# A change to a kernel

A Trainium2 kernel in Tile for eight cores. Each change is traced through the code before it is run; then its result is given, and at the end why.

## The inputs

From the reference program:

~~~python
kernel_name = 'mk_decoder_postln_d1_seqx_r8_509149'
~~~

The reference program's inputs, by name, type and shape, before any split over the cores:

~~~text
x: bfloat16 [4, 256, 256]
ctx_2048: bfloat16 [4, 256, 256]
mask_BxSxS2_ff0: bfloat16 [4, 256, 256]
L0_attn_Wqkv: bfloat16 [256, 2560]
L0_attn_Wo: bfloat16 [2048, 256]
L0_xattn_wq: bfloat16 [256, 256]
L0_xattn_bq: bfloat16 [256]
L0_xattn_wk: bfloat16 [256, 256]
L0_xattn_bk: bfloat16 [256]
L0_xattn_wv: bfloat16 [256, 256]
L0_xattn_bv: bfloat16 [256]
L0_xattn_wo: bfloat16 [256, 256]
L0_xattn_bo: bfloat16 [256]
L0_ffn_Wr: bfloat16 [16, 256]
L0_ffn_br: bfloat16 [16]
L0_ffn_W1: bfloat16 [1024, 256]
L0_ffn_W2: bfloat16 [256, 1024]
~~~

## The kernel

This version passes the check below.

~~~python
import numpy as np
import concourse.bass as bass
import concourse.tile as tile
from concourse import mybir
F32 = mybir.dt.float32
BF = mybir.dt.bfloat16
FH = mybir.dt.float16
ALU = mybir.AluOpType
ACTF = mybir.ActivationFunctionType
AX = mybir.AxisListType
MAGIC = 1536.0
NEG = -1.0e30
ORDER = ((3, 256), (0, 64), (1, 128), (2, 192))
def input_shard_spec():
    return {
        "x": (("core_a", "core_b"), None, None),
        "ctx_2048": (("core_a", "core_b"), None, None),
        "mask_BxSxS2_ff0": (("core_a", "core_b"), None, None),
    }
def _tables():
    d = 128
    inv = 1.0 / (10000.0 ** (np.arange(0, d, 2, dtype=np.float32) / d))
    ang = np.outer(np.arange(256, dtype=np.float32), inv).astype(np.float32)
    cos = np.concatenate([np.cos(ang), np.cos(ang)], axis=1).T
    sin = np.concatenate([np.sin(ang), np.sin(ang)], axis=1).T
    sgn = np.where(np.arange(128) < 64, 1.0, -1.0)[:, None].astype(np.float32)
    neg = -60000.0
    blobs = []
    for h in range(2):
        pos = 2 * np.arange(128) + h
        ms = []
        for b, n in ORDER:
            m = np.where(np.arange(n)[None, :] <= pos[b * 32:b * 32 + 32, None], 0.0, neg)
            ms.append(np.concatenate([m] * 4, axis=0))
        blobs.append(np.concatenate(ms, axis=1))
    tabh = np.stack(blobs).astype(np.float16)
    he = np.zeros((128, 2), np.float32)
    for i in range(128):
        he[i, (i // 16) % 2] = 1.0
    tabc = np.concatenate([cos, -sin * sgn, np.eye(128), he], axis=1).astype(np.float16)
    e16 = np.zeros((16, 1024), np.float16)
    for f in range(1024):
        e16[f // 64, f] = 1.0
    return np.ascontiguousarray(tabh), np.ascontiguousarray(tabc), e16
def kernel(tc, ins, outs):
    nc = tc.nc
    out = outs[0]
    tabh_np, tabc_np, e16_np = _tables()
    tabh_d = nc.inline_tensor(tabh_np, name="tabh")
    tabc_d = nc.inline_tensor(tabc_np, name="tabc")
    e16_d = nc.inline_tensor(e16_np, name="e16")
    x_d, ctx_d, mask_d = ins["x"], ins["ctx_2048"], ins["mask_BxSxS2_ff0"]
    with (
        tc.sbuf_pool(name="w", bufs=1) as wp,
        tc.sbuf_pool(name="r", bufs=4) as rp,
        tc.psum_pool(name="ps", bufs=1) as pp,
    ):
        cnt = [0]
        def W(shape, dt=FH, name=None):
            cnt[0] += 1
            return wp.tile(shape, dt, name=f"{name or 't'}_{cnt[0]}")
        NB = {"s": 3, "tp": 2, "mm": 2, "y": 1}
        class Pinned:
            def __init__(self, eng):
                self.eng = eng
            def __getattr__(self, name):
                f = getattr(self.eng, name)
                def call(*a, **k):
                    r = f(*a, **k)
                    tc.keep_in_program_order(r)
                    return r
                return call
        pe_, act, dve, pool = Pinned(nc.tensor), Pinned(nc.scalar), Pinned(nc.vector), Pinned(nc.gpsimd)
        def PS(tag, shape, dt=F32):
            cnt[0] += 1
            return pp.tile(shape, dt, name=f"{tag}_{cnt[0]}", tag=tag, bufs=NB[tag])
        cuts = (0, 16, 48, 80, 112, 128)
        evt = [W([128, 8, 256], BF, name=f"every{i}") for i in range(5)]
        evs = [evt[i][cuts[i]:cuts[i + 1]] for i in range(5)]
        wqkv_d = ins["L0_attn_Wqkv"].rearrange("(t p) n -> p t n", p=128)
        wqkv = W([128, 2, 2560], BF, name="wqkv")
        xT = W([128, 2, 256], BF, name="xT")
        nc.sync.dma_start_transpose(out=xT[:], in_=x_d[0, :, :])
        nc.scalar.dma_start(out=wqkv[:, :, 2048:2304], in_=wqkv_d[:, :, 2048:2304])
        tabc = W([128, tabc_np.shape[1]], name="tabc")
        nc.scalar.dma_start(out=tabc[:], in_=tabc_d[:, :])
        cosk, sink = tabc[:, 0:256], tabc[:, 256:512]
        ident = tabc[:, 512:640]
        nc.scalar.dma_start(out=wqkv[:, :, 0:512], in_=wqkv_d[:, :, 0:512])
        pid = nc.sync.partition_id()
        h = pid % 2
        cmask = W([128, 640], name="tabh")
        nc.sync.dma_start(out=cmask[:], in_=tabh_d[bass.ds(h, 1), :, :].rearrange("o p n -> p (o n)"))
        nc.scalar.dma_start(out=wqkv[:, :, 512:1024], in_=wqkv_d[:, :, 512:1024])
        nc.scalar.dma_start(out=wqkv[:, :, 2304:2560], in_=wqkv_d[:, :, 2304:2560])
        nc.sync.dma_start(out=wqkv[:, :, 1024:2048], in_=wqkv_d[:, :, 1024:2048])
        wo_a = W([128, 16, 256], BF, name="woa")
        nc.sync.dma_start(out=wo_a[:], in_=ins["L0_attn_Wo"].rearrange("(h p) n -> p h n", p=128))
        ctxT = W([128, 2, 256], BF, name="ctxT")
        wkT = W([128, 2, 256], BF, name="wkT")
        wvT = W([128, 2, 256], BF, name="wvT")
        w1T = W([128, 2, 1024], BF, name="w1T")
        w2T = W([128, 8, 256], BF, name="w2T")
        wrT = W([128, 2, 16], BF, name="wrT")
        nc.sync.dma_start_transpose(out=wrT[:], in_=ins["L0_ffn_Wr"][:, :])
        nc.sync.dma_start_transpose(out=ctxT[:], in_=ctx_d[0, :, :])
        nc.sync.dma_start_transpose(out=wkT[:], in_=ins["L0_xattn_wk"][:, :])
        nc.sync.dma_start_transpose(out=wvT[:], in_=ins["L0_xattn_wv"][:, :])
        nc.sync.dma_start_transpose(out=w1T[:], in_=ins["L0_ffn_W1"][:, :])
        nc.sync.dma_start_transpose(out=w2T[:], in_=ins["L0_ffn_W2"][:, :])
        maskt = W([128, 256], BF, name="maskt")
        nc.sync.dma_start(out=maskt[:].unsqueeze(1), in_=mask_d[0].rearrange("(i two) c -> i two c", two=2)[:, bass.ds(h, 1), :])
        peb = [W([128, 384], name="pe") for _ in range(4)]
        for p in range(4):
            pool.memset(peb[p][:], 0.0)
        wqn = W([128, 2, 256], BF, name="wqn")
        won = W([128, 2, 256], BF, name="won")
        bqk = W([128, 2, 2], BF, name="bqk")
        brow = W([1, 528], BF, name="brow")
        e16 = W([16, 1024], name="e16")
        pool.dma_start(out=wqn[:], in_=ins["L0_xattn_wq"].rearrange("(t p) n -> p t n", p=128))
        nc.sync.dma_start(out=bqk[:, 0, :], in_=ins["L0_xattn_bq"].rearrange("(t p) -> p t", p=128))
        nc.sync.dma_start(out=bqk[:, 1, :], in_=ins["L0_xattn_bk"].rearrange("(t p) -> p t", p=128))
        nc.sync.dma_start(out=won[:], in_=ins["L0_xattn_wo"].rearrange("(t p) n -> p t n", p=128))
        nc.sync.dma_start(out=brow[:, 0:256], in_=ins["L0_xattn_bv"].rearrange("(o n) -> o n", o=1))
        nc.sync.dma_start(out=brow[:, 256:512], in_=ins["L0_xattn_bo"].rearrange("(o n) -> o n", o=1))
        nc.sync.dma_start(out=brow[:, 512:528], in_=ins["L0_ffn_br"].rearrange("(o n) -> o n", o=1))
        nc.sync.dma_start(out=e16[:], in_=e16_d[:, :])
        ones = W([1, 128], name="ones")
        dve.memset(ones[:], 1.0)
        mhalf = W([128, 1], F32, name="mhalf")
        dve.memset(mhalf[:], -0.5)
        lnsts = W([128, 3, 9], F32, name="lnsts")
        dve.memset(lnsts[:], 0.0)
        dve.memset(lnsts[:, :, 8:9], 256 * 1e-5)
        scr = W([128, 1], F32, name="scr")
        act.activation(scr[:], mhalf[:], ACTF.Tanh)
        wz = W([128, 512], name="wz")
        dve.memset(wz[:], 0.0)
        def warm(n, rhs, lhs):
            wps = PS("mm", [128, 512])
            for _ in range(n):
                pe_.matmul(wps[:], lhsT=lhs, rhs=rhs, start=True, stop=True)
        warm(5, wz[:], wz[:, 0:128])
        def fill(n, ps, cols=512):
            for _ in range(n):
                pe_.matmul(ps[:, 0:cols], lhsT=wz[:, 0:128], rhs=wz[:, 0:cols], start=True, stop=True)
        vpid = nc.vector.partition_id()
        vh = vpid % 2
        xoT = W([128, 2, 128], BF, name="xoT")
        dve.tensor_copy(xoT[:].unsqueeze(2), xT[:].rearrange("p t (i two) -> p t two i", two=2)[:, :, bass.ds(vh, 1), :])
        csq = W([128, 2, 128], name="csq")
        tv = tabc[:, 0:512].rearrange("p (m i two) -> p m two i", m=2, two=2)
        dve.tensor_copy(csq[:, 0].unsqueeze(1), tv[:, 0, bass.ds(vh, 1), :])
        dve.tensor_scalar(csq[:, 1].unsqueeze(1), tv[:, 1, bass.ds(vh, 1), :], -1.0, None, ALU.mult)
        cosq, sinq = csq[:, 0], csq[:, 1]
        def k_mm(g):
            kp = PS("mm", [128, 2, 256])
            lo = 2048 + g * 128
            for t in range(2):
                pe_.matmul(kp[:, 0, :], lhsT=wqkv[:, t, lo:lo + 128], rhs=xT[:, t, :], start=(t == 0), stop=(t == 1))
            for s in range(2):
                for t in range(2):
                    pe_.matmul(kp[s * 64:s * 64 + 64, 1, :], lhsT=wqkv[:, t, lo + 64 - s * 64:lo + 128 - s * 64],
                               rhs=xT[:, t, :], start=(t == 0), stop=(t == 1))
            return kp
        kr = W([128, 2, 2, 256], name="kr")
        cs = tabc[:, 0:512].rearrange("p (m n) -> p m n", m=2)
        def k_rope(src, g):
            kt = W([128, 2, 256], name=f"kt{g}")
            dve.tensor_tensor(kt[:], src, cs, ALU.mult)
            return kt
        def k_add(eng, kt, g):
            eng.tensor_tensor(kr[:, 0, g], kt[:, 0], kt[:, 1], ALU.add)
            eng.tensor_tensor(kr[0:64, 1, g], kt[64:128, 0], kt[64:128, 1], ALU.add)
            eng.tensor_tensor(kr[64:128, 1, g], kt[0:64, 0], kt[0:64, 1], ALU.add)
        kp0 = k_mm(0)
        k_add(dve, k_rope(kp0[:], 0), 0)
        def wq_scale(wn, am=None):
            if am is None:
                am = W([128, 2], F32, name="wam")
                dve.tensor_reduce(am[:], wn[:], AX.X, ALU.max, apply_absolute_value=True)
            sc = W([128, 2], F32, name="wsc")
            dve.tensor_scalar(sc[:], am[:], 1.0 / 127.0, 1e-8, ALU.mult, ALU.max)
            iv = W([128, 2], F32, name="wiv")
            dve.reciprocal(iv[:], sc[:])
            return sc, iv
        def wq_clip(eng, wn, iv):
            a = W([128, 2, 256], name="wqa")
            b = W([128, 2, 256], name="wqb")
            for i in range(2):
                eng.tensor_scalar(a[:, i], wn[:, i], iv[:, i:i + 1], MAGIC, ALU.mult, ALU.add)
            for i in range(2):
                eng.tensor_scalar(b[:, i], a[:, i], MAGIC - 127.0, MAGIC + 127.0, ALU.max, ALU.min)
            return b
        qa = W([128, 4, 16, 32], name="qa")
        qb = W([128, 4, 16, 32], name="qb")
        cq = cosq.rearrange("p (b t) -> p b t", b=4).unsqueeze(1).to_broadcast([128, 4, 4, 32])
        sq = sinq.rearrange("p (b t) -> p b t", b=4).unsqueeze(1).to_broadcast([128, 4, 4, 32])
        def q_mm(c, tag):
            qps = PS(tag, [128, 4, 128])
            for j in range(4):
                hd = c * 4 + j
                for t in range(2):
                    pe_.matmul(qps[:, j, :], lhsT=wqkv[:, t, hd * 128:(hd + 1) * 128], rhs=xoT[:, t, :],
                               start=(t == 0), stop=(t == 1))
            return qps
        def q_evac(qps, c):
            qsb = W([128, 4, 128], name=f"qsb{c}")
            act.copy(qsb[:], qps[:])
            return qsb
        def q_rope(qsb, c):
            srcv = qsb[:].rearrange("p h (b t) -> p h b t", b=4)
            for q, tab in ((qa, cq), (qb, sq)):
                (pool if q is qb and c >= 1 else dve).tensor_tensor(q[:, :, c * 4:(c + 1) * 4, :].rearrange("p b h t -> p h b t"), srcv, tab, ALU.mult)
        q0 = q_mm(0, "s")
        qs0 = q_evac(q0, 0)
        q_rope(qs0, 0)
        q1 = q_mm(1, "s")
        qs1 = q_evac(q1, 1)
        kp1 = k_mm(1)
        q_rope(qs1, 1)
        kc1 = W([128, 2, 256], name="kc1")
        act.copy(kc1[:], kp1[:])
        SC = 0.08838834764831845 / 30.0
        outT = W([128, 16, 4, 32], name="outT")
        sums = W([128, 16], F32, name="sums")
        rinv = W([128, 16], F32, name="rinv")
        nmx = W([128, 16], F32, name="nmx")
        units = (((3, 0, 256), (0, 256, 64)), ((1, 0, 128), (2, 128, 192)))
        cofs = (0, 320)
        pTs = [W([128, 2, 3, 128], name="pT") for _ in range(4)]
        sp, pes, tpt = {}, {}, {}
        def S(p):
            if p > 7:
                return
            sps = sp[p] = PS("s", [128, 320])
            hq = p // 2
            for blk, lo, n in units[p % 2]:
                for m in range(2):
                    pe_.matmul(sps[:, lo:lo + n], lhsT=(qa, qb)[m][:, blk, 4 * hq:4 * hq + 4, :], rhs=kr[:, m, hq // 2, 0:n],
                               start=(m == 0), stop=(m == 1))
        def tanh(p):
            if p < 8:
                act.activation(sp[p][:], sp[p][:], ACTF.Tanh, scale=SC)
        def rowmax(p, i):
            if p > 7:
                return
            blk, lo, n = units[p % 2][i]
            co = cofs[p % 2] + lo
            k = 2 * p + i
            dve.tensor_tensor_reduce(out=sp[p][:, lo:lo + n], in0=sp[p][:, lo:lo + n], in1=cmask[:, co:co + n],
                                     scale=-30.0, scalar=3.0e38, op0=ALU.add, op1=ALU.min, accum_out=nmx[:, k:k + 1])
        def exp_(p):
            pes[p] = peb[p % 4]
            for i, (blk, lo, n) in enumerate(units[p % 2]):
                k = 2 * p + i
                act.activation(pes[p][:, lo:lo + n], sp[p][:, lo:lo + n], ACTF.Exp, scale=-1.0,
                               bias=nmx[:, k:k + 1], accum_out=sums[:, k:k + 1])
        def recip(p):
            dve.reciprocal(rinv[:, 2 * p:2 * p + 2], sums[:, 2 * p:2 * p + 2])
        def norm(p):
            for i, (blk, lo, n) in enumerate(units[p % 2]):
                k = 2 * p + i
                if p < 6:
                    pool.tensor_scalar(pes[p][:, lo:lo + n], pes[p][:, lo:lo + n], rinv[:, k:k + 1], 0.0, ALU.mult, ALU.add)
                else:
                    dve.tensor_scalar(pes[p][:, lo:lo + n], pes[p][:, lo:lo + n], rinv[:, k:k + 1], None, ALU.mult)
        chunks = (((3, 0), (3, 1), (0, 0)), ((1, 0), (2, 0), (2, 1)))
        def transp(p):
            tpt[p] = PS("tp", [128, 3, 128], FH)
            for i in range(3):
                pe_.transpose(tpt[p][:, i, :], pes[p][:, i * 128:(i + 1) * 128], ident)
        def evacP(p, cp=dve.tensor_copy):
            if p >= 0:
                cp(pTs[p // 2][:, p % 2], tpt[p][:])
        pvs = {}
        def pv(quad):
            g, pT = quad // 2, pTs[quad]
            o = pvs[quad] = PS("mm", [128, 4, 4, 32])
            for u in range(2):
                for i, (blk, kb) in enumerate(chunks[u]):
                    pe_.matmul(o[:, blk], lhsT=vsb[:, kb, g * 128:(g + 1) * 128], rhs=pT[:, u, i, :],
                               start=(kb == 0), stop=(kb == 1 or blk < 2))
        def pv_evac(quad):
            ov = outT[:, quad * 4:(quad + 1) * 4].rearrange("p h b t -> p b h t")
            (dve.tensor_copy if quad == 0 else act.copy)(ov, pvs[quad][:])
        yps = PS("y", [128, 256])
        def wo_mm(quad, i0=0, i1=4):
            for hd in range(quad * 4 + i0, quad * 4 + i1):
                pe_.matmul(yps[:], lhsT=outT[:, hd, :, :], rhs=wo_a[:, hd, :], start=(hd == 0), stop=(hd == 15))
                if hd == 0:
                    for t in range(2):
                        pe_.matmul(yps[:, t * 128:(t + 1) * 128], lhsT=xoT[:, t, :], rhs=ident, start=False, stop=False)
        S(0)
        S(1)
        tanh(0)
        kt1 = k_rope(kc1[:], 1)
        vps = PS("mm", [128, 2, 256])
        for kb in range(2):
            for t in range(2):
                pe_.matmul(vps[:, kb, :], lhsT=xT[:, t, kb * 128:(kb + 1) * 128], rhs=wqkv[:, t, 2304:2560],
                           start=(t == 0), stop=(t == 1))
        vsb = W([128, 2, 256], name="vsb")
        q2 = q_mm(2, "tp")
        rowmax(0, 0)
        rowmax(0, 1)
        S(2)
        q3 = q_mm(3, "tp")
        he = W([128, 2], F32, name="he")
        bk32 = W([128, 2], F32, name="bk32")
        for p in range(8):
            tanh(p + 1)
            if p == 0:
                act.copy(vsb[:], vps[:])
            exp_(p)
            if p == 0:
                qs2 = q_evac(q2, 2)
            if p == 1:
                qs3 = q_evac(q3, 3)
            if p < 7:
                rowmax(p + 1, 0)
                evacP(p - 2)
                rowmax(p + 1, 1)
                if p == 5:
                    pv_evac(0)
            if p == 0:
                k_add(dve, kt1, 1)
            if p == 7:
                evacP(5)
            recip(p)
            if p == 2:
                q_rope(qs3, 3)
            norm(p)
            if p == 2:
                scq, ivq = wq_scale(wqn, amq)
            if p == 0:
                q_rope(qs2, 2)
            if p == 1:
                amq = W([128, 2], F32, name="amq")
                dve.tensor_reduce(amq[:], wqn[:], AX.X, ALU.max, apply_absolute_value=True)
            if p == 2:
                pool.tensor_copy(he[:], tabc[:, 640:642])
            if p == 1:
                transp(0)
            S(p + 3)
            if p < 3:
                fill(3 if p == 0 else 2, yps, 256)
            if p == 5:
                sfill = PS("s", [128, 512])
            if p == 6:
                fill(1, sfill)
                wo_mm(0)
            if p > 1:
                transp(p - 1)
            if p in (3, 5):
                pv((p - 3) // 2)
            if p == 7:
                pv(2)
        pv_evac(1)
        pv_evac(2)
        bqw = wq_clip(pool, wqn, ivq)
        iq = W([128, 2, 256], name="iq")
        pool.tensor_scalar(iq[:], bqw[:], 1.0, -MAGIC, ALU.mult, ALU.add)
        pool.tensor_copy(bk32[:], bqk[:, 1, :])
        transp(7)
        evacP(6)
        evacP(7)
        wo_mm(1, 0, 2)
        o3 = outT[:, 12:16].rearrange("p h b t -> p b h t")
        pv3 = []
        def pv_half(u):
            o = PS("mm", [128, 2, 4, 32])
            pv3.append(o)
            for i, (blk, kb) in enumerate(chunks[u]):
                j = {0: 0, 3: 1, 1: 0, 2: 1}[blk]
                pe_.matmul(o[:, j], lhsT=vsb[:, kb, 128:256], rhs=pTs[3][:, u, i, :], start=(kb == 0), stop=(kb == 1 or blk < 2))
        pv_half(0)
        act.copy(o3[:, 0:4:3], pv3[0][:])
        wo_mm(1, 2, 3)
        pv_half(1)
        wo_mm(1, 3, 4)
        wo_mm(2)
        wam3 = W([128, 2], F32, name="wam")
        dve.tensor_reduce(wam3[:], won[:], AX.X, ALU.max, apply_absolute_value=True)
        dve.tensor_copy(o3[:, 1:3], pv3[1][:])
        sco, ivo = wq_scale(won, wam3)
        oso = W([128, 2], F32, name="oso")
        wo_mm(3)
        lnn = [0]
        def ln_stats(yp):
            st = lnsts[:, lnn[0], :]
            lnn[0] += 1
            dve.bn_stats(st[:, 0:6], yp)
            mv = W([128, 2], F32, name="lnmv")
            dve.bn_aggr(mv[:], st)
            rs = W([128, 1], F32, name="lnrs")
            pool.tensor_tensor(rs[:], mv[:, 1:2], mhalf[:], ALU.pow)
            return mv[:, 0:1], rs[:]
        def center(yp, mean):
            d = W([128, 256], F32, name="lnd")
            dve.tensor_scalar(d[:], yp, mean, None, ALU.subtract)
            return d
        def quant_apply(src, c, sc):
            a = W([128, 256], mybir.dt.int16, name="qA")
            dve.tensor_scalar(a[:], src, c, -127.0, ALU.mult, ALU.max)
            o = W([128, 256], name="qO")
            dve.tensor_scalar(o[:], a[:], 127.0, sc, ALU.min, ALU.mult)
            return o
        def tr_mm(src, n=2):
            ps = PS("tp", [128, n, 128], FH)
            for t in range(n):
                pe_.transpose(ps[:, t, :], src[:, t * 128:(t + 1) * 128], ident)
            return ps
        def tr_evac(ps):
            r = W([128, 2, 128], name="trT")
            dve.tensor_copy(r[:], ps[:])
            return r
        mean, rs1 = ln_stats(yps[:])
        d1 = center(yps[:], mean)
        am = W([128, 1], F32, name="am")
        dve.tensor_reduce(am[:], d1[:], AX.X, ALU.max, apply_absolute_value=True)
        rsE = W([128, 1], F32, name="rsE")
        pool.tensor_scalar(rsE[:], rs1, 1.0e8, 0.0, ALU.mult, ALU.add)
        ia = W([128, 1], F32, name="ia")
        dve.reciprocal(ia[:], am[:])
        amr = W([128, 1], F32, name="amr")
        pool.tensor_scalar(amr[:], am[:], rs1, 0.0, ALU.mult, ALU.add)
        sx = W([128, 1], F32, name="sx")
        pool.tensor_scalar(sx[:], amr[:], 1.0 / 127.0, 1e-8, ALU.mult, ALU.max)
        cx = W([128, 1], F32, name="cx")
        dve.tensor_scalar(cx[:], ia[:], 127.0, rsE[:], ALU.mult, ALU.min)
        xq = quant_apply(d1[:], cx[:], sx[:])
        dve.tensor_scalar(oso[:], sco[:], -MAGIC, None, ALU.mult)
        x1f = W([128, 256], F32, name="x1f")
        pool.tensor_scalar(x1f[:], d1[:], rs1, 0.0, ALU.mult, ALU.add)
        x1hi = W([128, 256], name="x1hi")
        pool.tensor_copy(x1hi[:], x1f[:])
        x1lo = W([128, 256], name="x1lo")
        pool.tensor_tensor(x1lo[:], x1f[:], x1hi[:], ALU.subtract)
        sq4 = W([128, 2], F32, name="sq4")
        bq4 = W([128, 2], F32, name="bq4")
        act.activation(sq4[:], scq[:], ACTF.Copy, scale=0.25)
        act.activation(bq4[:], bqk[:, 0, :], ACTF.Copy, scale=0.25)
        wqT = W([128, 2, 256], name="wqT")
        for t in range(2):
            ps = PS("tp", [128, 2, 128], FH)
            for oh in range(2):
                pe_.transpose(ps[:, oh, :], iq[:, oh, t * 128:(t + 1) * 128], ident)
            act.copy(wqT[:, t, :].rearrange("p (a b) -> p a b", a=2), ps[:])
        kd = W([128, 2, 2, 256], name="kd")
        bke = W([128, 2, 2], F32, name="bke")
        for j in range(2):
            act.activation(bke[:, j, :], he[:], ACTF.Copy, scale=bk32[:, j:j + 1])
        for j in range(2):
            kxp = PS("mm", [128, 256])
            for t in range(2):
                pe_.matmul(kxp[:], lhsT=wkT[:, t, j * 128:(j + 1) * 128], rhs=ctxT[:, t, :], start=(t == 0), stop=(t == 1))
            for e in range(2):
                act.activation(kd[:, j, e, :], kxp[:], ACTF.Identity, scale=he[:, e:e + 1], bias=bke[:, j, e:e + 1])
        vx = W([128, 2, 16, 17], name="vx")
        pool.memset(vx[:, :, :, 16:17], 1.0)
        for kb in range(2):
            vxp = PS("s", [128, 16, 16])
            for t in range(2):
                pe_.matmul(vxp[:], lhsT=ctxT[:, t, kb * 128:(kb + 1) * 128], rhs=wvT[:, t, :], start=(t == 0), stop=False)
            pe_.matmul(vxp[:], lhsT=ones[:], rhs=brow[:, 0:256], start=False, stop=True)
            act.copy(vx[:, kb, :, 0:16], vxp[:])
        xfill = PS("s", [128, 512])
        fill(4, xfill)
        xq_ps = tr_mm(xq)
        fill(1, xfill)
        xqT = tr_evac(xq_ps)
        qT = W([128, 2, 128], name="qT")
        for j in range(2):
            qp = PS("mm", [128, 128])
            for t in range(2):
                pe_.matmul(qp[:], lhsT=wqT[:, t, j * 128:(j + 1) * 128], rhs=xqT[:, t, :], start=(t == 0), stop=(t == 1))
            if j:
                dve.tensor_scalar(qT[:, j], qp[:], sq4[:, j:j + 1], bq4[:, j:j + 1], ALU.mult, ALU.add)
            else:
                act.activation(qT[:, j], qp[:], ACTF.Identity, scale=sq4[:, j:j + 1], bias=bq4[:, j:j + 1])
        fill(1, xfill)
        nmx2 = W([128, 16], F32, name="nmx2")
        opsb = PS("y", [128, 512])
        ops = opsb[:, 0:272].rearrange("p (h d) -> p h d", d=17)
        XACT = (1,)
        xs, xp, xt, xpt, xm = {}, {}, {}, {}, {}
        def xqk(p):
            j, r0 = p // 4, (p % 4) * 32
            if p == 0:
                xs[p] = [PS("s", [128, 256])[:] for e in range(2)]
            else:
                xt2 = PS("s", [128, 2, 256])
                xs[p] = [xt2[:, 0], xt2[:, 1]]
            if p == 0:
                for e in range(2):
                    pe_.matmul(xs[p][e], lhsT=qT[r0:r0 + 32, j], rhs=kd[r0:r0 + 32, j, e], start=True, stop=True)
            else:
                pe_.matmul(xt2[:], lhsT=qT[r0:r0 + 32, j], rhs=kd[r0:r0 + 32, j], start=True, stop=True)
        def xmax(p, e):
            k = 2 * p + e
            if e == 0:
                xm[p] = rp.tile([128, 2, 256], F32, name=f"xm{p}", tag="xm")
            dve.tensor_tensor_reduce(out=xm[p][:, e], in0=xs[p][e], in1=maskt[:], scale=-1.0, scalar=3.0e38,
                                     op0=ALU.add, op1=ALU.min, accum_out=nmx2[:, k:k + 1])
        def xevac(p):
            xpt[p] = rp.tile([128, 2, 2, 128], FH, name=f"xpt{p}", tag="xpt")
            if p in XACT:
                act.copy(xpt[p][:], xt[p][:])
            else:
                dve.tensor_copy(xpt[p][:], xt[p][:])
        ogrp = [(0, ops)]
        def osl(h0, n):
            g0, t = [g for g in ogrp if g[0] <= h0][-1]
            return t[:, h0 - g0:h0 - g0 + n, :]
        def xpv(p):
            if p in (5, 7):
                ogrp.append((2 * p, PS("tp", [128, 16, 17])))
            for e in range(2):
                hd = 2 * p + e
                for kb in range(2):
                    pe_.matmul(osl(hd, 1)[:, 0, :], lhsT=xpt[p][:, e, kb, :], rhs=vx[:, kb, hd, :], start=(kb == 0), stop=(kb == 1))
        xqk(0)
        xqk(1)
        fill(2, PS("mm", [128, 512]))
        xqk(2)
        rin2 = W([128, 16, 1], F32, name="rin2")
        hmx = W([128, 16], F32, name="hmx")
        def amh(h0, n):
            dve.reciprocal(rin2[:, h0:h0 + n], osl(h0, n)[:, :, 16:17])
            dve.tensor_reduce(hmx[:, h0:h0 + n], osl(h0, n)[:, :, 0:16], AX.X, ALU.max, apply_absolute_value=True)
        bow = wq_clip(pool, won, ivo)
        io = W([128, 2, 256], name="io")
        for i in range(2):
            pool.tensor_scalar(io[:, i], bow[:, i], sco[:, i:i + 1], oso[:, i:i + 1], ALU.mult, ALU.add)
        for i in range(5):
            pool.memset(evt[i][:, 0, 0:2], 0.0)
        for p in range(8):
            xp[p] = rp.tile([128, 2, 256], FH, name=f"xpe{p}", tag="xpe")
            for e in range(2):
                k = 2 * p + e
                xmax(p, e)
                if e == 0 and p >= 3 and p - 3 not in XACT:
                    xevac(p - 3)
                act.activation(xp[p][:, e], xm[p][:, e], ACTF.Exp, scale=-1.0, bias=nmx2[:, k:k + 1])
            if p >= 2 and p - 2 in XACT:
                xevac(p - 2)
            if p + 3 < 8:
                xqk(p + 3)
            if p == 5:
                wops = PS("s", [128, 2, 2, 128], FH)
            if p >= 3:
                xpv(p - 3)
            xt[p] = PS("tp" if p % 4 < 2 else "mm", [128, 2, 2, 128], FH)
            for e in range(2):
                for kb in range(2):
                    pe_.transpose(xt[p][:, e, kb, :], xp[p][:, e, kb * 128:(kb + 1) * 128], ident)
            if p == 5:
                for t in range(2):
                    for oh in range(2):
                        pe_.transpose(wops[:, t, oh, :], io[:, oh, t * 128:(t + 1) * 128], ident)
            for _ in range(2 if p < 4 else 1 if p < 6 else 0):
                pe_.matmul(opsb[:, 272:512], lhsT=wz[:, 0:128], rhs=wz[:, 0:240], start=True, stop=True)
        xevac(5)
        xpv(5)
        xevac(6)
        xpv(6)
        amh(0, 10)
        xevac(7)
        woT = W([128, 2, 256], name="woT")
        act.copy(woT[:].rearrange("p t (a b) -> p t a b", a=2), wops[:])
        ox = W([128, 256], F32, name="ox")
        def oxm(h0, n):
            dve.tensor_tensor(ox[:, h0 * 16:(h0 + n) * 16].rearrange("p (h d) -> p h d", d=16), osl(h0, n)[:, :, 0:16],
                              rin2[:, h0:h0 + n].to_broadcast([128, n, 16]), ALU.mult)
        amh(10, 4)
        oxm(0, 10)
        xpv(7)
        y2 = PS("mm", [128, 256])
        pe_.matmul(y2[:], lhsT=ones[:], rhs=brow[:, 256:512], start=True, stop=False)
        pe_.matmul(y2[:], lhsT=ident, rhs=x1hi[:], start=False, stop=False)
        pe_.matmul(y2[:], lhsT=ident, rhs=x1lo[:], start=False, stop=False)
        fill(4, PS("s", [128, 512]))
        act.activation(scr[:], xp[7][:, 1, 255:256], ACTF.Gelu)
        amh(14, 2)
        oxm(10, 4)
        am2 = W([128, 1], F32, name="am2")
        hms = W([128, 16], F32, name="hms")
        dve.tensor_tensor_reduce(out=hms[:], in0=hmx[:], in1=rin2[:, :, 0], scale=1.0, scalar=0.0,
                                 op0=ALU.mult, op1=ALU.max, accum_out=am2[:])
        oxm(14, 2)
        so = W([128, 1], F32, name="so")
        dve.tensor_scalar(so[:], am2[:], 1.0 / 127.0, 1e-8, ALU.mult, ALU.max)
        ioo = W([128, 1], F32, name="ioo")
        dve.reciprocal(ioo[:], so[:])
        oq = quant_apply(ox[:], ioo[:], so[:])
        oqT = tr_evac(tr_mm(oq))
        for t in range(2):
            pe_.matmul(y2[:], lhsT=oqT[:, t, :], rhs=woT[:, t, :], start=False, stop=(t == 1))
        fill(5, PS("s", [128, 512]))
        mean, rs2 = ln_stats(y2[:])
        d2 = center(y2[:], mean)
        x2hi = W([128, 256], name="x2hi")
        dve.tensor_scalar(x2hi[:], d2[:], rs2, None, ALU.mult)
        hps_ = tr_mm(x2hi)
        y3 = PS("mm", [128, 256])
        pe_.matmul(y3[:], lhsT=ident, rhs=x2hi[:], start=True, stop=False)
        x2lo = W([128, 256], name="x2lo")
        dve.scalar_tensor_tensor(x2lo[:], d2[:], rs2, x2hi[:], ALU.mult, ALU.subtract)
        x2hT = tr_evac(hps_)
        lps_ = tr_mm(x2lo)
        pe_.matmul(y3[:], lhsT=ident, rhs=x2lo[:], start=False, stop=False)
        hpss = []
        lps = PS("y", [128, 16])
        pe_.matmul(lps[:], lhsT=ones[:], rhs=brow[:, 512:528], start=True, stop=False)
        for t in range(2):
            pe_.matmul(lps[:], lhsT=x2hT[:, t, :], rhs=wrT[:, t, :], start=False, stop=False)
        def h_mm(q):
            hpss.append(PS("s" if q < 3 else "tp", [128, 2, 128]))
            for i in range(2):
                f = q * 2 + i
                for t in range(2):
                    pe_.matmul(hpss[q][:, i, :], lhsT=w1T[:, t, f * 128:(f + 1) * 128], rhs=x2hT[:, t, :],
                               start=(i == 0 and t == 0), stop=False)
        x2lT = tr_evac(lps_)
        h_mm(0)
        for t in range(2):
            pe_.matmul(lps[:], lhsT=x2lT[:, t, :], rhs=wrT[:, t, :], start=False, stop=(t == 1))
        h_mm(1)
        m8 = W([128, 8], F32, name="m8")
        dve.max(m8[:], lps[:])
        nm = W([128, 16], BF, name="nm")
        dve.tensor_scalar(nm[:], lps[:], m8[:, 3:4], NEG, ALU.is_lt, ALU.mult)
        h_mm(2)
        nmps = PS("mm", [16, 128])
        pe_.matmul(nmps[:], lhsT=nm[:], rhs=ident, start=True, stop=True)
        h_mm(3)
        nmT = W([16, 128], BF, name="nmT")
        dve.tensor_copy(nmT[:], nmps[:])
        gT = W([128, 8, 128], name="gT")
        for f in range(8):
            pe_.matmul(hpss[f // 2][:, f % 2, :], lhsT=e16[:, f * 128:(f + 1) * 128], rhs=nmT[:], start=False, stop=(f % 2 == 1))
        for f, n in ((0, 2), (2, 2), (4, 2), (6, 1), (7, 1)):
            act.activation(gT[:, f:f + n, :], hpss[f // 2][:, f % 2:f % 2 + n], ACTF.Gelu)
        for f in range(8):
            pe_.matmul(y3[:], lhsT=gT[:, f, :], rhs=w2T[:, f, :], start=False, stop=(f == 7))
        mean, rs3 = ln_stats(y3[:])
        d3 = center(y3[:], mean)
        x3 = W([128, 256], BF, name="x3")
        dve.tensor_scalar(x3[:], d3[:], rs3, None, ALU.mult)
        ov = out.rearrange("b (p two) c -> p b (two c)", two=2)
        with tc.collective(replica_groups=[list(range(8))], shared_outs=evs, sems=5) as cc:
            for i in range(5):
                cc.remote_dma_broadcast_einops(evs[i], x3[cuts[i]:cuts[i + 1], :], remote_sem=cc.sems[i], repeat="R p f -> S p R f")
            for i in range(5):
                cc.wait_inc(cc.sems[i], 16, acquire=[evs[i]])
        for i in range(5):
            (nc.sync, nc.scalar)[i % 2].dma_start(out=ov[cuts[i]:cuts[i + 1]], in_=evs[i].rearrange("p (b h) c -> p b (h c)", h=2))
~~~

## The check

Each version is built for the chip and then run in the instruction-level simulator with its race detector on. The run must end, and the outputs must be finite and agree with the reference within bounds. A version can fail by a data race, a semaphore race, a deadlock, NaN or inf, wrong values, a read of memory that it has not written, or a refusal by the build. The simulator fills memory that was never written with NaN and refuses most reads of bytes that still belong to an earlier tile. Tile gives a tile its slot at its first write; tiles of one tag take their slots in the order in which the code first writes them, while other ready work may be reordered; a deadlock over slots is found when the kernel is built.

## Change 1, to the kernel above

~~~diff
--- before.py
+++ after.py
@@ -633,14 +633,13 @@
         nm = W([128, 16], BF, name="nm")
         dve.tensor_scalar(nm[:], lps[:], m8[:, 3:4], NEG, ALU.is_lt, ALU.mult)
         h_mm(2)
-        nmps = PS("mm", [16, 128])
-        pe_.matmul(nmps[:], lhsT=nm[:], rhs=ident, start=True, stop=True)
         h_mm(3)
-        nmT = W([16, 128], BF, name="nmT")
-        dve.tensor_copy(nmT[:], nmps[:])
+        nme = W([128, 16, 64], name="nme")
+        for b0, n in ((0, 4), (4, 12)):
+            dve.tensor_copy(nme[:, b0:b0 + n], nm[:, b0:b0 + n].unsqueeze(2).to_broadcast([128, n, 64]))
         gT = W([128, 8, 128], name="gT")
         for f in range(8):
-            pe_.matmul(hpss[f // 2][:, f % 2, :], lhsT=e16[:, f * 128:(f + 1) * 128], rhs=nmT[:], start=False, stop=(f % 2 == 1))
+            pe_.matmul(hpss[f // 2][:, f % 2, :], lhsT=nme[:, 2 * f:2 * f + 2, :], rhs=ident, start=False, stop=(f % 2 == 1))
         for f, n in ((0, 2), (2, 2), (4, 2), (6, 1), (7, 1)):
             act.activation(gT[:, f:f + n, :], hpss[f // 2][:, f % 2:f % 2 + n], ACTF.Gelu)
         for f in range(8):
~~~

### Trace

1. The single hunk, line by line.
   - `nmps` (tag "mm", [16,128] F32) and its matmul with `lhsT=nm[:]`, `rhs=ident` go; `nmT` ([16,128] BF) and its copy go.
   - `nme` = W([128,16,64]) in FH is new, written by two `dve.tensor_copy` calls over b 0..3 and 4..15, source `nm` (BF [128,16]) broadcast by 64.
   - The eight closing matmuls into `hpss` take `lhsT=nme[:, 2*f:2*f+2, :]`, `rhs=ident` in place of `e16` and `nmT`. `e16` stays loaded and has no reader.

2. Is the algebra the same? Before: `nmps[b, tok] = sum_p nm[p,b]*ident[p,tok] = nm[tok,b]`; then `out[m, tok] = sum_b e16[b, f*128+m]*nmT[b,tok]`, with e16 one where `b == (f*128+m)//64`. So out[m,tok] = nm[tok, 2f + m//64]. After: lhsT flattened has column m = (b-2f)*64 + j, value nm[p, 2f + m//64]; times the identity gives nm[m's block] at tok. For f=0, blocks 0,1; f=3, blocks 6,7; f=7, blocks 14,15. The mapping agrees.

3. What values does `nm` hold, and does the new dtype keep them? `dve.tensor_scalar(nm[:], lps[:], m8[:, 3:4], NEG, ALU.is_lt, ALU.mult)` gives 0 or 1 times -1.0e30, stored as BF, whose range holds it. `nmT` was BF too, and `nmps` F32. The new tile is `W([128, 16, 64], name="nme")`, and `def W(shape, dt=FH, name=None)` makes it float16. The largest finite float16 magnitude is 65504. The `_tables` code itself uses -60000.0 where the table is float16. The copy computes in fp32 and converts on write, so -1e30 becomes -inf in `nme`, or -65504 if the conversion saturates.

4. Does the -inf case matter? Expert masks exist for every token: `m8[:, 3:4]` is the fourth largest of 16 logits, so up to 12 of 16 entries per token are below it and masked. `nme` therefore holds -inf in many places. The matmul is `sum_p nme[p,m]*ident[p,tok]`; ident is zero off the diagonal, and 0 * -inf is NaN. For an output (m, tok), any partition p other than tok with a masked block b contributes NaN. With 128 tokens, nearly every block is masked for some token, so whole rows of `hpss` become NaN. In the old code the products were -1e30 * 0 = 0 in finite BF, which is why the same trick was harmless there.

5. If the conversion saturated instead, -65504 would be added to h before Gelu and give 0, and the values would come out right. The Trainium skill does not say how a narrowing fp32 to fp16 write treats overflow. The usual conversion yields infinity, and the code's choice of -60000.0 for the float16 tables fits that.

6. Mixed operands of the matmul: `nme` FH with `ident` FH is a plain pair; output 128 x 128 F32, accumulating in the group with `start=False, stop=(f % 2 == 1)`. The old pair was FH `e16` with BF `nmT`, so legality is no worse. lhsT has [128 partitions, 2, 64], contiguous 128 columns, K = 128; `rhs` has 128 partitions. Shapes fit.

7. Copy operands: `nm[:, b0:b0+n].unsqueeze(2).to_broadcast([128,n,64])` against `nme[:, b0:b0+n]`: [128,4,64] and [128,12,64], covering all 16 blocks. Every byte read by the matmuls is written under that name.

8. Tags: removing `nmps` leaves "mm" with `y3` as its last tile, so no later allocation waits on the missing one. `h_mm(3)` takes "tp" after `lps_`, whose reader `x2lT` precedes it. Pinned order on PE: `h_mm(3)` then the f loop, which waits for `nme` on DVE; DVE needs `nm`, which needs `lps`, completed before by PE. No cycle.

9. Space: `nme` adds 2048 bytes per partition and `nmT` frees 256. The total cannot be fully checked here, but the growth is small.

10. Weighing: the certain item is -1e30 narrowed to float16, met at the first `dve.tensor_copy`, before any output. It is then spread by 0 * inf in the f loop and passes through Gelu, `y3` and the last layer norm to every core's output. No race or cycle competes. The expected failure is non-finite values, with a small chance of saturation making it pass.

Verdict before the run: it produces NaN or inf (chance of passing: 6 in 100).

### Result

The version produced NaN or inf.

~~~text
concourse.bass_interp.WorkerFailure: Worker process crashed during simulation: 1 (exit code 1), 2 (exit code 1), 3 (exit code 1), 4 (exit code 1), 5 (exit code 1), 6 (exit code 1), 7 (exit code 1), 8 (exit code 1)
Worker 1 raised bass_rust.NonfiniteError: the PE array's copy of I-896's weights has 12992 nonfinite elements, 79.296875%
(The other workers' errors are in this exception's `raised`, and on stderr.)
~~~

## Trying a fix

Steps 3 and 4 found it: `nme` defaults to float16, so -1.0e30 overflows. The 12992 nonfinite elements are 79.296875% of one 128 x 128 `lhsT=nme[...]` load: 203 masked token-block entries times 64. The cure is a dtype whose range holds `NEG`, as `nm` has.

~~~diff
--- before.py
+++ after.py
@@ -635,5 +635,5 @@
         h_mm(2)
         h_mm(3)
-        nme = W([128, 16, 64], name="nme")
+        nme = W([128, 16, 64], BF, name="nme")
         for b0, n in ((0, 4), (4, 12)):
             dve.tensor_copy(nme[:, b0:b0 + n], nm[:, b0:b0 + n].unsqueeze(2).to_broadcast([128, n, 64]))
~~~

With `BF` the copies keep 0 or the finite mask value, off-diagonal products are zero, and each hidden value receives its own mask once, as before. The pair of a bfloat16 `lhsT` and the float16 `ident` already ran in the removed `nmps` matmul. The tile stays at 2048 bytes per partition, and the order and slots are unchanged. The remaining risk is a second fault that the early stop hid; the mapping in step 2 holds, so it is small. Chance of passing: 95 in 100.

The patched version passed the check.

The pass confirms that the finite mask in `BF` removes the nonfinite weights and that no second fault was hidden behind the stop; the patched version was not run on a chip. The patch cures the overflow itself, adds no order and keeps the whole change. It leaves `e16`, its table and its DMA in place, which nothing reads any more and which could be removed.

## Why change 1 failed

The rule is that a constant has to fit the dtype of every tile that stores it. It comes from the code: `NEG` lies outside float16, and BF holds it. Before the change the mask was protected because `nm` and `nmT` were BF and `nmps` F32, so it never passed through a float16 tile.

The failing version was not run on a chip.

The trace in hindsight. Step 3 decided it: the default `dt=FH` of `W` set against -1.0e30.

Step 10 is right that the narrowing is "met at the first `dve.tensor_copy`": the value arises there. The message objects only later, at the PE array's copy of the weights. The further path, "passes through Gelu, `y3` and the last layer norm", was not run, because the simulation ended at the weights.

The open doubt of steps 3 and 5, infinity or -65504, is settled for the simulator: it does not saturate. Step 5 had rested on "the usual conversion", a guess. Step 4's "up to 12 of 16" agrees with the count, since a mean of 75% over all experts leaves room for 203 of 256 entries in one load.

The algebra of step 2 and the shapes of steps 6 and 7 hold: the patched version passed with them unchanged.

To carry over. When a change moves a mask constant into a new tile, check the tile's dtype, default argument included, against the constant's magnitude: -1.0e30 fits BF and not float16, and a matmul with an identity multiplies every such entry by zeros.
